# A change to a kernel

A Trainium2 kernel in Tile. Each change is traced through the code before it is run; then its result is given, and at the end why.

## The inputs

From the reference program:

~~~python
kernel_name = 'mk_cond_seq_d4_seqx_r4_7ec04a'
~~~

The reference program's inputs, by name, type and shape:

~~~text
x: float32 [4, 512, 256]
condB_gatescore: float32 [4]
itok_B_0_15: int32 [4]
itok_B_0_7: int32 [4]
itok_B_34_63: int32 [4]
fside_Bx16xSxS_0: float32 [4, 16, 512, 512]
mask_Bx1xSxS_bk0: bool [4, 1, 512, 512]
L0_cond_Wq: float32 [256, 256]
L0_cond_bq: float32 [256]
L0_cond_Wk: float32 [256, 256]
L0_cond_bk: float32 [256]
L0_cond_Wv: float32 [256, 256]
L0_cond_bv: float32 [256]
L0_cond_Wo: float32 [256, 256]
L0_cond_bo: float32 [256]
L0_cond_W1: float32 [256, 1024]
L0_cond_b1: float32 [1024]
L0_cond_W2: float32 [1024, 256]
L0_cond_b2: float32 [256]
L0_cond_gamma1: float32 [256]
L0_cond_beta1: float32 [256]
L0_cond_gamma2: float32 [256]
L0_cond_beta2: float32 [256]
L1_cond_down_W: float32 [64, 256]
L1_cond_down_b: float32 [64]
L1_cond_up_W: float32 [256, 64]
L1_cond_up_b: float32 [256]
L1_cond_expert_W: float32 [16, 64, 64]
L1_cond_expert_b: float32 [16, 64]
L1_cond_domain_emb: float32 [16, 64]
L1_cond_ln_gamma: float32 [256]
L1_cond_ln_beta: float32 [256]
L2_cond_Wi: float32 [8, 256, 1024]
L2_cond_bi: float32 [8, 1024]
L2_cond_Wo: float32 [8, 1024, 256]
L2_cond_bo: float32 [8, 256]
L2_cond_gamma: float32 [8, 256]
L2_cond_beta: float32 [8, 256]
L3_cond_W_ada: float32 [256, 512]
L3_cond_b_ada: float32 [512]
L3_cond_Wq: float32 [256, 256]
L3_cond_bq: float32 [256]
L3_cond_Wk: float32 [256, 256]
L3_cond_bk: float32 [256]
L3_cond_Wv: float32 [256, 256]
L3_cond_bv: float32 [256]
L3_cond_Wo: float32 [256, 256]
L3_cond_bo: float32 [256]
L3_cond_W1: float32 [256, 1024]
L3_cond_b1: float32 [1024]
L3_cond_W2: float32 [1024, 256]
L3_cond_b2: float32 [256]
L3_cond_g2: float32 [256]
L3_cond_beta2: float32 [256]
~~~

## The kernel

This version passes the check below.

~~~python
import math
from contextlib import ExitStack
import numpy as np
import concourse.bass as bass
import concourse.tile as tile
from concourse import mybir
from concourse.masks import make_identity
from concourse._compat import with_exitstack
F32 = mybir.dt.float32
F32R = mybir.dt.float32r
BF16 = mybir.dt.bfloat16
I32 = mybir.dt.int32
U8 = mybir.dt.uint8
AF = mybir.ActivationFunctionType
ALU = mybir.AluOpType
AX = mybir.AxisListType
B, T, D, H, DH, FF = 4, 512, 256, 16, 16, 1024
P = 128
NT = T // P
KT = D // P
FC = FF // P
A = 64
NEG = -1.0e30
MARKS = []
@with_exitstack
def kernel_body(ctx, tc, I, out):
    nc = tc.nc
    sb = ctx.enter_context(tc.tile_pool(name="sb", bufs=1))
    psp = ctx.enter_context(tc.tile_pool(name="psp", bufs=1, space=bass.MemoryType.PSUM))
    drp = ctx.enter_context(tc.tile_pool(name="drp", bufs=1, space=bass.MemoryType.DRAM))
    cnt = [0]
    MARKS.clear()
    def mark(l):
        MARKS.append((nc.get_next_instruction_name(), l))
    def uid(s):
        cnt[0] += 1
        return f"{s}_{cnt[0]}"
    def st(shape, dt, tag, bufs=1):
        return sb.tile(shape, dt, tag=tag, name=uid(tag), bufs=bufs)
    def pt(shape, tag, bufs):
        return psp.tile(shape, F32, tag=tag, name=uid(tag), bufs=bufs)
    def mm_bank():
        return pt([P, 512], "mm", 1)
    ident = st([P, P], F32, "ident")
    make_identity(nc, ident)
    negid = st([P, P], BF16, "negid")
    nc.scalar.mul(negid, ident, NEG)
    one1 = st([1, 1], F32, "one1")
    nc.gpsimd.memset(one1, 1.0)
    mhalf = st([P, NT], F32, "mhalf")
    nc.gpsimd.memset(mhalf, -0.5)
    cmask = st([P, T], BF16, "cmask")
    nc.gpsimd.memset(cmask, 0.0)
    nc.gpsimd.affine_select(
        cmask[:, T - P :], cmask[:, T - P :], [[-1, P]], ALU.is_ge, NEG, base=0, channel_multiplier=1
    )
    def col_load(src, n, tag):
        t = st([P, n], F32, tag)
        nc.sync.dma_start(t, src.rearrange("(n p) -> p n", p=P))
        return t
    def row_bcast(src, n, tag, bufs=1):
        t = st([P, n], F32, tag, bufs)
        nc.sync.dma_start(t, src.partition_broadcast(P))
        return t
    def split(hi, lo, src):
        nc.vector.tensor_copy(hi, src)
        nc.vector.tensor_tensor(lo, src, hi.bitcast(F32), ALU.subtract)
    def dh(ap):
        return ap.rearrange("p (h d) -> p d h", d=DH)
    def mm3(o, l, r, start, stop):
        nc.tensor.matmul(o, l[0], r[0], start=start, stop=False)
        nc.tensor.matmul(o, l[0], r[1], start=False, stop=False)
        nc.tensor.matmul(o, l[1], r[0], start=False, stop=stop)
    def sl(pair, *idx):
        return tuple(t[idx] for t in pair)
    def load_w(src, k, n, tag, gamma=None, scale=None, hook=None, perm=False):
        raw = st([P, 2048], F32, "stage", 3)
        rv = raw[:, : k * n].rearrange("p (k n) -> p k n", n=n)
        nc.sync.dma_start(rv, src)
        if perm:
            raw2 = st([P, 2048], F32, "stage", 3)
            rv2 = raw2[:, : k * n].rearrange("p (k n) -> p k n", n=n)
            for kk in range(k):
                nc.vector.tensor_copy(rv2[:, kk].rearrange("p (d h) -> p d h", d=DH), dh(rv[:, kk]))
            rv = rv2
        if hook is not None:
            hook(rv)
        if gamma is not None:
            for kk in range(k):
                nc.vector.tensor_scalar(
                    rv[:, kk], rv[:, kk], gamma[:, kk : kk + 1], 1.0 if scale is None else scale, ALU.mult, ALU.mult
                )
        elif scale is not None:
            nc.vector.tensor_scalar(rv, rv, scale, None, ALU.mult)
        hi = st([P, k, n], F32R, tag + "h")
        lo = st([P, k, n], F32R, tag + "l")
        split(hi, lo, rv)
        return hi, lo
    def fold_cols(rv, k, n, beta, bias_row, tag, scale=None, perm=False):
        m = n // P
        br = st([1, n], F32, "brow", 1)
        nc.sync.dma_start(br, bias_row.rearrange("(o n) -> o n", o=1))
        if perm:
            br2 = st([1, n], F32, "g", 2)
            nc.vector.tensor_copy(br2.rearrange("p (d h) -> p d h", d=DH), dh(br))
            br = br2
        ps = mm_bank()
        for f in range(m):
            fs = slice(f * P, (f + 1) * P)
            nc.tensor.matmul(ps[:, f : f + 1], br[:, fs], one1, start=True, stop=beta is None)
            if beta is not None:
                for kk in range(k):
                    nc.tensor.matmul(
                        ps[:, f : f + 1], rv[:, kk, fs], beta[:, kk : kk + 1], start=False, stop=kk == k - 1
                    )
        o = st([P, m], F32, tag)
        nc.vector.tensor_scalar(o, ps[:, :m], 1.0 if scale is None else scale, None, ALU.mult)
        return o
    def fold_row(rv, k, beta, bias_b, tag):
        ps = mm_bank()
        for kk in range(k):
            nc.tensor.matmul(
                ps[:, :D], beta[:, kk : kk + 1].to_broadcast([P, P]), rv[:, kk, :], start=kk == 0, stop=kk == k - 1
            )
        o = st([P, D], F32, tag)
        nc.vector.tensor_tensor(o, ps[:, :D], bias_b, ALU.add)
        return o
    def ln_stats(x, eps):
        s6 = st([P, NT, 6], F32, "s6", 2)
        mv = st([P, NT, 2], F32, "mv", 3)
        for i in range(NT):
            nc.vector.bn_stats(s6[:, i], x[:, i])
            nc.vector.bn_aggr(mv[:, i], s6[:, i])
        ve = st([P, NT], F32, "ve", 2)
        nc.vector.tensor_scalar(ve, mv[:, :, 1], eps, None, ALU.add)
        rs = st([P, NT], F32, "rs", 3)
        nc.gpsimd.tensor_tensor(rs, ve, mhalf, ALU.pow)
        return mv, rs
    def ln_plain(x, eps):
        mv, rs = ln_stats(x, eps)
        h = st([P, NT, D], F32, "act", 2)
        for i in range(NT):
            nc.gpsimd.tensor_scalar(h[:, i], x[:, i], mv[:, i, 0:1], rs[:, i : i + 1], ALU.subtract, ALU.mult)
        return h
    def ln_affine(h, x, eps, gam, bet):
        mv, rs = ln_stats(x, eps)
        for i in range(NT):
            nc.vector.scalar_tensor_tensor(h[:, i], x[:, i], mv[:, i, 0:1], gam, ALU.subtract, ALU.mult)
            nc.vector.scalar_tensor_tensor(h[:, i], h[:, i], rs[:, i : i + 1], bet, ALU.mult, ALU.add)
    def trans_split(h):
        hi = st([P, KT, T], F32R, "hTh", 2)
        lo = st([P, KT, T], F32R, "hTl", 2)
        for k in range(KT):
            ps = mm_bank()
            for i in range(NT):
                nc.tensor.transpose(ps[:, i * P : (i + 1) * P], h[:, i, k * P : (k + 1) * P], ident)
            nc.scalar.copy(hi[:, k], ps)
            nc.vector.tensor_tensor(lo[:, k], ps, hi[:, k].bitcast(F32), ALU.subtract)
        return hi, lo
    vaug = []
    for j in range(2):
        v = st([P, NT, 18, 17], F32, f"vaug{j}")
        nc.gpsimd.memset(v, 0.0)
        nc.gpsimd.memset(v[:, :, 0:16, 16:17], 1.0)
        vaug.append(v)
    vcount = [0]
    def qkv(hT, W):
        scr = []
        for n, (w, bcol) in enumerate(((W["q"], W["bq"]), (W["k"], W["bk"]))):
            s = drp.tile([3, D, T], BF16, tag=f"scr{n}", name=uid("scr"), bufs=2)
            for f in range(KT):
                ps = mm_bank()
                for k in range(KT):
                    mm3(ps, sl(w, slice(None), k, slice(f * P, (f + 1) * P)), sl(hT, slice(None), k), k == 0, k == KT - 1)
                hml = st([P, 3, T], BF16, "qk", 1)
                r1 = st([P, T], F32, "g", 2)
                nc.scalar.activation(hml[:, 0], ps, AF.Identity, bias=bcol[:, f : f + 1])
                nc.vector.scalar_tensor_tensor(r1, ps, bcol[:, f : f + 1], hml[:, 0], ALU.add, ALU.subtract)
                nc.gpsimd.tensor_scalar(hml[:, 1], r1, 1.0, None, ALU.mult)
                nc.vector.tensor_tensor(hml[:, 2], r1, hml[:, 1], ALU.subtract)
                nc.sync.dma_start(s[:, f * P : (f + 1) * P, :].rearrange("c p t -> p c t"), hml)
            scr.append(s)
        va = vaug[vcount[0] % 2]
        vcount[0] += 1
        for i in range(NT):
            ps = mm_bank()
            for k in range(KT):
                mm3(ps[:, :D], sl(hT, slice(None), k, slice(i * P, (i + 1) * P)), sl(W["v"], slice(None), k), k == 0, k == KT - 1)
            nc.scalar.copy(va[:, i, 0:16, 0:16], ps[:, :D].rearrange("p (h d) -> p h d", d=DH))
        return scr[0], scr[1], va
    def attention(qkva, W, causal, bias=None, mask=None):
        qs, ks, va = qkva
        vflat = va.rearrange("p i h e -> p i (h e)")
        ctxt = st([P, NT, D], F32, "ctx", 1)
        for f in range(KT):
            qst = st([96, 8, T], BF16, "qst", 1)
            kst = st([96, 8, T], BF16, "kst", 1)
            qv, kv = (z.rearrange("c (d h) t -> (c d) h t", h=H)[:, 8 * f : 8 * f + 8] for z in (qs, ks))
            for r0, c in ((0, 0), (16, 0), (32, 0), (48, 1), (64, 1), (80, 2)):
                nc.sync.dma_start(qst[r0 : r0 + 16], qv[16 * c : 16 * c + 16])
            for r0, n in ((0, 48), (48, 32), (80, 16)):
                nc.sync.dma_start(kst[r0 : r0 + n], kv[:n])
            for gg in range(2):
                g = 2 * f + gg
                av = pt([P, 512], "av", 1)
                for i in range(NT):
                    nk = i + 1 if causal else NT
                    sc = st([P, 4, T], F32, "stage", 3)
                    if bias is not None:
                        nc.sync.dma_start(
                            sc, bias[4 * g : 4 * g + 4, i * P : (i + 1) * P, :].rearrange("h q k -> q h k")
                        )
                    mx = st([P, 4], F32, "mx", 4)
                    PT = st([P, 4, NT, P], F32, "PT", 2)
                    for hh in range(4):
                        h8 = 4 * gg + hh
                        ps = pt([P, 512], "s", 2)
                        if mask is not None:
                            nc.tensor.matmul(ps, negid, mask[:, i], start=True, stop=False)
                        nc.tensor.matmul(
                            ps[:, : nk * P],
                            qst[:, h8, i * P : (i + 1) * P],
                            kst[:, h8, : nk * P],
                            start=mask is None, stop=True,
                        )
                        add = cmask[:, (NT - nk) * P :] if causal else sc[:, hh]
                        nc.vector.tensor_tensor_reduce(
                            sc[:, hh, : nk * P], ps[:, : nk * P], add, -1.0, 3.0e38, ALU.add, ALU.min,
                            accum_out=mx[:, hh : hh + 1],
                        )
                        nc.gpsimd.tensor_scalar(
                            sc[:, hh, : nk * P], sc[:, hh, : nk * P], -1.0, mx[:, hh : hh + 1], ALU.mult, ALU.add
                        )
                        pp = pt([P, 512], "pt", 2)
                        for c in range(nk):
                            nc.tensor.transpose(pp[:, c * P : (c + 1) * P], sc[:, hh, c * P : (c + 1) * P], ident)
                        nc.scalar.activation(PT[:, hh, :nk].rearrange("p c q -> p (c q)"), pp[:, : nk * P], AF.Exp)
                    for c in range(nk):
                        for hh in range(4):
                            h = 4 * g + hh
                            nc.tensor.matmul(
                                av[32 * hh : 32 * hh + 32, i * P : (i + 1) * P],
                                vflat[:, c, 17 * h : 17 * h + 32],
                                PT[:, hh, c],
                                start=c == 0, stop=c == nk - 1, tile_position=(0, 32 * hh),
                            )
                avs = st([P, T], F32, "avs", 1)
                nc.scalar.copy(avs, av)
                ps = pt([P, 512], "pt", 2)
                for i in range(NT):
                    nc.tensor.transpose(ps[:, i * P : (i + 1) * P], avs[:, i * P : (i + 1) * P], ident)
                pv = ps.rearrange("p (i h e) -> p i h e", i=NT, h=4)
                rc = st([P, NT, 4, 1], F32, "rc", 2)
                nc.vector.reciprocal(rc, pv[:, :, :, 16:17])
                for i in range(NT):
                    nc.vector.tensor_tensor(
                        ctxt[:, i, 64 * g : 64 * g + 64].rearrange("p (h d) -> p h d", d=DH),
                        pv[:, i, :, 0:16],
                        rc[:, i].to_broadcast([P, 4, DH]),
                        ALU.mult,
                    )
        return ctxt
    def proj_tok(lT, w, i, k_list):
        ps = mm_bank()
        n = len(k_list)
        for x, k in enumerate(k_list):
            mm3(ps[:, :D], sl(lT, slice(None), k, slice(i * P, (i + 1) * P)), sl(w, slice(None), k), x == 0, x == n - 1)
        return ps[:, :D]
    def ffn(hT, w1, w2, b1, kind):
        acc = [pt([P, 2, D], "acc", 2) for _ in range(2)]
        for c in range(FC):
            ps = mm_bank()
            cs = slice((c % 4) * P, (c % 4 + 1) * P)
            for k in range(KT):
                mm3(ps, sl(w1[c // 4], slice(None), k, cs), sl(hT, slice(None), k), k == 0, k == KT - 1)
            g = st([P, T], F32, "g", 2)
            if kind == "gelu":
                nc.scalar.activation(g, ps, AF.Gelu, bias=b1[:, c : c + 1])
            else:
                nc.scalar.activation(g, ps, AF.Tanh, bias=b1[1][:, c : c + 1], scale=0.851)
                nc.gpsimd.tensor_scalar(g, g, 1.0, 1.0, ALU.mult, ALU.add)
                nc.vector.scalar_tensor_tensor(g, ps, b1[0][:, c : c + 1], g, ALU.add, ALU.mult)
            gh = st([P, T], F32R, "gh", 2)
            gl = st([P, T], F32R, "gl", 2)
            nc.scalar.copy(gh, g)
            nc.vector.tensor_tensor(gl, g, gh.bitcast(F32), ALU.subtract)
            wh, wl = w2[c // 4][0][:, c % 4], w2[c // 4][1][:, c % 4]
            for i in range(NT):
                o = acc[i // 2][:, i % 2]
                ts_ = slice(i * P, (i + 1) * P)
                first, last = c == 0 and i % 2 == 0, c == FC - 1
                nc.tensor.matmul(o, gh[:, ts_], wh, start=first, stop=False, skip_group_check=True)
                nc.tensor.matmul(o, gh[:, ts_], wl, start=False, stop=False, skip_group_check=True)
                nc.tensor.matmul(o, gl[:, ts_], wh, start=False, stop=last, skip_group_check=True)
        return acc
    w2d = lambda a, k: a.rearrange("(k p) n -> p k n", p=P)
    W0 = {}
    def prep_attn(pre, Wd, gamma, beta):
        mark("prep")
        bo = row_bcast(I[f"{pre}_bo"], D, "g", 2)
        r = {}
        for c, sc in (("q", 0.25), ("k", None), ("v", None)):
            def hook(rv):
                r["b"] = fold_cols(rv, KT, D, beta, I[f"{pre}_b{c}"], f"A_fb{c}", sc, c != "v")
            Wd[c] = load_w(w2d(I[f"{pre}_W{c}"], KT), KT, D, f"A_W{c}", gamma, sc, hook, c != "v")
            Wd["b" + c] = r["b"]
        bvf = r["b"]
        def hooko(rv):
            r["o"] = fold_row(rv, KT, bvf, bo, "A_fbo")
        Wd["o"] = load_w(w2d(I[f"{pre}_Wo"], KT), KT, D, "A_Wo", None, None, hooko)
        Wd["bo"] = r["o"]
    def load_ffn(src1, src2, gamma, hook=None, scale2=None):
        w1, w2 = [], []
        for n in range(2):
            raw = st([P, 2048], F32, "stage", 3)
            rv = raw[:, :1024].rearrange("p (k n) -> p k n", n=FF // 2)
            nc.sync.dma_start(rv, src1[:, :, n * 512 : n * 512 + 512])
            if hook is not None:
                hook(rv, n)
            if gamma is not None:
                for k in range(KT):
                    nc.vector.tensor_scalar(rv[:, k], rv[:, k], gamma[:, k : k + 1], None, ALU.mult)
            w1.append((st([P, KT, FF // 2], F32R, "F1h", 3), st([P, KT, FF // 2], F32R, "F1l", 3)))
            split(*w1[-1], rv)
            r2 = raw[:, 1024:].rearrange("p (k n) -> p k n", n=D)
            nc.sync.dma_start(r2, src2[:, 4 * n : 4 * n + 4])
            if scale2 is not None:
                nc.vector.tensor_scalar(r2, r2, scale2, None, ALU.mult)
            w2.append((st([P, FC // 2, D], F32R, "F2h", 2), st([P, FC // 2, D], F32R, "F2l", 2)))
            split(*w2[-1], r2)
        return w1, w2
    def prep_ffn(pre, Wd, gamma, beta, sig):
        mark("prep")
        b1 = col_load(I[f"{pre}_b1"], FC, "F_b1")
        def hook(rv, n):
            ps = mm_bank()
            for f in range(4):
                for kk in range(KT):
                    nc.tensor.matmul(
                        ps[:, f : f + 1], rv[:, kk, f * P : (f + 1) * P], beta[:, kk : kk + 1],
                        start=kk == 0, stop=kk == KT - 1,
                    )
            nc.vector.tensor_tensor(b1[:, 4 * n : 4 * n + 4], ps[:, :4], b1[:, 4 * n : 4 * n + 4], ALU.add)
        Wd["w1"], Wd["w2"] = load_ffn(
            w2d(I[f"{pre}_W1"], KT), w2d(I[f"{pre}_W2"], FC), gamma, hook, 0.5 if sig else None
        )
        if sig:
            b17 = st([P, FC], F32, "F_b17")
            nc.vector.tensor_scalar(b17, b1, 0.851, None, ALU.mult)
            Wd["b1"] = (b1, b17)
        else:
            Wd["b1"] = b1
        Wd["b2"] = row_bcast(I[f"{pre}_b2"], D, "F_b2")
    X, XA, Q, C = {}, {}, {}, {}
    gate = row_bcast(I["condB_gatescore"], B, "gate")
    def l0_pre(b):
        mark(f"l0pre.{b}")
        x = st([P, NT, D], F32, "X", 4)
        nc.sync.dma_start(x, I["x"][b].rearrange("(i p) d -> p i d", p=P))
        h = ln_plain(x, 1e-5)
        hT = trans_split(h)
        X[b] = x
        Q[b] = qkv(hT, W0)
    def l0_att(b):
        mark(f"l0att.{b}")
        C[b] = attention(Q[b], W0, True)
    def l0_post(b):
        mark(f"wo.{b}")
        x, c = X[b], C[b]
        cT = trans_split(c)
        x1 = st([P, NT, D], F32, "act", 2)
        for i in range(NT):
            ps = proj_tok(cT, W0["o"], i, range(KT))
            nc.vector.tensor_tensor(x1[:, i], ps, W0["bo"], ALU.add)
            nc.gpsimd.tensor_tensor(x1[:, i], x[:, i], x1[:, i], ALU.add)
        XA[b] = x1
    def l0_ffn(b):
        mark(f"l0_ffn.{b}")
        x, x1 = X[b], XA[b]
        hT = trans_split(ln_plain(x1, 1e-5))
        for i in range(NT):
            nc.gpsimd.tensor_tensor(x1[:, i], x1[:, i], x[:, i], ALU.subtract)
            nc.gpsimd.tensor_tensor(x1[:, i], x1[:, i], W0["b2"], ALU.add)
        acc = ffn(hT, W0["w1"], W0["w2"], W0["b1"], "gelu")
        for i in range(NT):
            nc.vector.tensor_tensor(x1[:, i], acc[i // 2][:, i % 2], x1[:, i], ALU.add)
            nc.vector.scalar_tensor_tensor(x[:, i], x1[:, i], gate[:, b : b + 1], x[:, i], ALU.mult, ALU.add)
    W1 = {}
    def prep_l1():
        mark("prep")
        raw = st([P, 2048], F32, "stage", 3)
        dw = raw[:A, :D]
        nc.sync.dma_start(dw, I["L1_cond_down_W"])
        ps = mm_bank()
        for k in range(KT):
            nc.tensor.transpose(ps[:, k * A : (k + 1) * A], dw[:, k * P : (k + 1) * P], ident[:A, :A])
        dwt = st([P, KT, A], F32, "g", 2)
        nc.scalar.copy(dwt, ps[:, : KT * A].rearrange("p (k a) -> p k a", a=A))
        W1["down"] = (st([P, KT, A], F32R, "dwh"), st([P, KT, A], F32R, "dwl"))
        split(*W1["down"], dwt)
        raw = st([P, 2048], F32, "stage", 3)
        uw = raw[:, : KT * A].rearrange("p (k a) -> p k a", a=A)
        nc.sync.dma_start(uw, I["L1_cond_up_W"].rearrange("(k p) a -> p k a", p=P))
        ps = mm_bank()
        for k in range(KT):
            nc.tensor.transpose(ps[:A, k * P : (k + 1) * P], uw[:, k], ident)
        uwt = st([A, D], F32, "g", 2)
        nc.scalar.copy(uwt, ps[:A, :D])
        W1["up"] = (st([A, D], F32R, "uwh"), st([A, D], F32R, "uwl"))
        split(*W1["up"], uwt)
        db = st([A, 1], F32, "db")
        nc.sync.dma_start(db, I["L1_cond_down_b"].rearrange("(a o) -> a o", o=1))
        W1["db"] = db
        W1["ub"] = row_bcast(I["L1_cond_up_b"], D, "ub")
        W1["g"] = row_bcast(I["L1_cond_ln_gamma"], D, "l1g")
        W1["be"] = row_bcast(I["L1_cond_ln_beta"], D, "l1b")
        ids = st([A, B], I32, "ids")
        nc.sync.dma_start(ids, I["itok_B_0_15"].partition_broadcast(A))
        idf = st([A, B], F32, "idf")
        nc.vector.tensor_copy(idf, ids)
        ge = st([A, B], F32, "ge")
        nc.vector.tensor_scalar(ge, idf, 0.0, None, ALU.is_ge)
        val = st([A, B], F32, "val")
        nc.vector.tensor_scalar(val, idf, 15.0, None, ALU.is_le)
        nc.vector.tensor_tensor(val, val, ge, ALU.mult)
        inv = st([A, B], F32, "inv")
        nc.vector.tensor_scalar(inv, val, -1.0, 1.0, ALU.mult, ALU.add)
        idc = st([1, B], I32, "idc")
        nc.vector.tensor_scalar(idc, ids[0:1], 0, 15, ALU.max, ALU.min)
        W1["ex"] = []
        for b in range(B):
            rv = nc.sync.value_load(idc[0:1, b : b + 1], min_val=0, max_val=15)
            ew = st([A, A], F32, "ew", 2)
            nc.sync.dma_start(ew, I["L1_cond_expert_W"][bass.ds(rv, 1)].rearrange("e o a -> (e o) a"))
            eb = st([A, 2], F32, "eb", 2)
            nc.sync.dma_start(eb[:, 0:1], I["L1_cond_expert_b"][bass.ds(rv, 1)].rearrange("e a -> a e"))
            nc.sync.dma_start(eb[:, 1:2], I["L1_cond_domain_emb"][bass.ds(rv, 1)].rearrange("e a -> a e"))
            ps = mm_bank()
            nc.tensor.transpose(ps[:A, :A], ew, ident[:A, :A])
            we = st([A, A], F32, "we", 2)
            nc.vector.tensor_scalar(we, ident[:A, :A], inv[:, b : b + 1], None, ALU.mult)
            nc.vector.scalar_tensor_tensor(we, ps[:A, :A], val[:, b : b + 1], we, ALU.mult, ALU.add)
            pair = (st([A, A], F32R, f"weh{b}"), st([A, A], F32R, f"wel{b}"))
            split(*pair, we)
            bb = st([A, 1], F32, f"ebb{b}")
            nc.vector.scalar_tensor_tensor(bb, eb[:, 0:1], val[:, b : b + 1], eb[:, 1:2], ALU.mult, ALU.add)
            W1["ex"].append((pair, bb))
    def l1(b):
        mark(f"l1.{b}")
        x = X[b]
        xT = trans_split(x)
        ps = mm_bank()
        for k in range(KT):
            mm3(ps[:A], sl(W1["down"], slice(None), k), sl(xT, slice(None), k), k == 0, k == KT - 1)
        g = st([P, T], F32, "g", 2)
        nc.scalar.activation(g[:A], ps[:A], AF.Gelu, bias=W1["db"])
        gh = st([P, T], F32R, "gh", 2)
        gl = st([P, T], F32R, "gl", 2)
        split(gh[:A], gl[:A], g[:A])
        pair, bb = W1["ex"][b]
        ps = mm_bank()
        mm3(ps[:A], pair, (gh[:A], gl[:A]), True, True)
        gh2 = st([P, T], F32R, "gh", 2)
        gl2 = st([P, T], F32R, "gl", 2)
        nc.scalar.activation(gh2[:A], ps[:A], AF.Identity, bias=bb)
        nc.vector.scalar_tensor_tensor(gl2[:A], ps[:A], bb, gh2[:A].bitcast(F32), ALU.add, ALU.subtract)
        xr = st([P, NT, D], F32, "act", 2)
        for i in range(NT):
            nc.gpsimd.tensor_tensor(xr[:, i], x[:, i], W1["ub"], ALU.add)
            ps = mm_bank()
            ts_ = slice(i * P, (i + 1) * P)
            mm3(ps[:, :D], (gh2[:A, ts_], gl2[:A, ts_]), W1["up"], True, True)
            nc.vector.tensor_tensor(xr[:, i], ps[:, :D], xr[:, i], ALU.add)
        ln_affine(x, xr, 1e-5, W1["g"], W1["be"])
    W2 = {}
    def prep_l2_idx():
        ids = st([1, B], I32, "ids2")
        nc.sync.dma_start(ids, I["itok_B_0_7"].rearrange("(o b) -> o b", o=1))
        nc.vector.tensor_scalar(ids, ids, 0, 7, ALU.max, ALU.min)
        W2["ids"] = ids
    def l2(b):
        mark(f"l2.{b}")
        x = X[b]
        rv = nc.sync.value_load(W2["ids"][0:1, b : b + 1], min_val=0, max_val=7)
        dsl = bass.ds(rv, 1)
        w1, w2 = load_ffn(
            I["L2_cond_Wi"][dsl].rearrange("e (k p) n -> p (e k) n", p=P),
            I["L2_cond_Wo"][dsl].rearrange("e (k p) n -> p (e k) n", p=P),
            None,
        )
        b1 = st([P, FC], F32, "E_b1", 2)
        nc.sync.dma_start(b1, I["L2_cond_bi"][dsl].rearrange("e (n p) -> p (e n)", p=P))
        rows = st([P, 3, D], F32, "E_rows", 1)
        for n, nm in enumerate(("bo", "gamma", "beta")):
            nc.sync.dma_start(rows[:, n], I[f"L2_cond_{nm}"][dsl].rearrange("e d -> (e d)").partition_broadcast(P))
        xT = trans_split(x)
        acc = ffn(xT, w1, w2, b1, "gelu")
        xr = st([P, NT, D], F32, "act", 2)
        for i in range(NT):
            nc.gpsimd.tensor_tensor(xr[:, i], x[:, i], rows[:, 0], ALU.add)
            nc.vector.tensor_tensor(xr[:, i], acc[i // 2][:, i % 2], xr[:, i], ALU.add)
        ln_affine(x, xr, 1e-12, rows[:, 1], rows[:, 2])
    W3 = {}
    half = D // 2
    freqs = np.exp(np.arange(half, dtype=np.float32) * np.float32(-math.log(10000.0) / (half - 1))).astype(np.float32)
    def prep_ada():
        mark("prep")
        fr = st([P, 1], F32, "fr")
        io = st([P, 1], F32, "io")
        nc.sync.dma_start(fr, I["freqs"].rearrange("(p o) -> p o", o=1))
        ids = st([P, B], I32, "ids3")
        nc.sync.dma_start(ids, I["itok_B_34_63"].partition_broadcast(P))
        tf = st([P, B], F32, "tf")
        nc.vector.tensor_copy(tf, ids)
        q0 = st([P, B], F32, "q0")
        qh = st([P, B], BF16, "q0h")
        ql = st([P, B], F32, "q0l")
        nc.vector.tensor_scalar(q0, tf, 0.01, None, ALU.mult)
        nc.vector.tensor_copy(qh, q0)
        nc.vector.tensor_tensor(ql, q0, qh, ALU.subtract)
        nc.vector.scalar_tensor_tensor(tf, qh, -100.0, tf, ALU.mult, ALU.add)
        nc.vector.scalar_tensor_tensor(tf, ql, -100.0, tf, ALU.mult, ALU.add)
        nc.vector.scalar_tensor_tensor(tf, tf, 0.01, q0, ALU.mult, ALU.add)
        nc.vector.tensor_scalar(tf, tf, 4000.0, None, ALU.mult)
        e = st([P, B], F32, "e3")
        nc.vector.tensor_scalar(e, tf, fr, None, ALU.mult)
        s = st([P, 2, B], F32, "s3")
        ni = st([P, B], I32, "ni")
        nf = st([P, B], F32, "nf")
        y = st([P, B], F32, "y3")
        C1 = 6.28125
        C2 = float(np.float32(2 * math.pi - C1))
        C3 = float(2 * math.pi - C1 - float(np.float32(2 * math.pi - C1)))
        for n in range(2):
            nc.vector.tensor_scalar(y, e, 1.0 / (2 * math.pi), 0.25 * n, ALU.mult, ALU.add)
            nc.vector.tensor_copy(ni, y)
            nc.vector.tensor_copy(nf, ni)
            nc.vector.scalar_tensor_tensor(y, nf, -C1, e, ALU.mult, ALU.add)
            nc.vector.scalar_tensor_tensor(y, nf, -C2, y, ALU.mult, ALU.add)
            nc.vector.scalar_tensor_tensor(y, nf, -C3, y, ALU.mult, ALU.add)
            if n:
                nc.vector.tensor_scalar(y, y, math.pi / 2, None, ALU.add)
            nc.vector.tensor_scalar(nf, y, math.pi, -2 * math.pi, ALU.is_gt, ALU.mult)
            nc.vector.tensor_tensor(y, y, nf, ALU.add)
            nc.vector.tensor_scalar(nf, y, -math.pi, 2 * math.pi, ALU.is_lt, ALU.mult)
            nc.vector.tensor_tensor(y, y, nf, ALU.add)
            nc.vector.tensor_scalar(y, y, 3.14159, -3.14159, ALU.min, ALU.max)
            nc.scalar.activation(s[:, n], y, AF.Sin)
        th = st([P, 2, B], F32, "th3")
        nc.scalar.activation(th, s, AF.Tanh, scale=0.5)
        nc.vector.tensor_scalar(th, th, 0.5, 0.5, ALU.mult, ALU.add)
        nc.vector.tensor_tensor(s, s, th, ALU.mult)
        W3["emb"] = s
    def ada(b):
        raw = st([P, 2048], F32, "stage", 3)
        wa = raw[:, : KT * 2 * D].rearrange("p (k n) -> p k n", n=2 * D)
        nc.sync.dma_start(wa, w2d(I["L3_cond_W_ada"], KT))
        bb = raw[:, 1024:1536]
        nc.sync.dma_start(bb, I["L3_cond_b_ada"].partition_broadcast(P))
        ps = mm_bank()
        for k in range(KT):
            nc.tensor.matmul(ps, W3["emb"][:, k, b : b + 1].to_broadcast([P, P]), wa[:, k], start=k == 0, stop=k == KT - 1)
        ss = st([P, 2, D], F32, "ss", 1)
        nc.vector.tensor_tensor(ss.rearrange("p n d -> p (n d)"), ps, bb, ALU.add)
        nc.vector.tensor_scalar(ss[:, 0], ss[:, 0], 1.0, None, ALU.add)
        return ss
    def l3_pre(b):
        mark(f"l3pre.{b}")
        ss = ada(b)
        x = X[b]
        ln_affine(x, x, 1e-5, ss[:, 0], ss[:, 1])
        hT = trans_split(x)
        Q[b] = qkv(hT, W3)
    def l3_att(b):
        mark(f"l3att.{b}")
        m8 = st([P, NT, T // 4], I32, "qk", 1)
        nc.sync.dma_start(m8, I["mask_Bx1xSxS_bk0"][b, 0].rearrange("(i p) k -> p i k", p=P))
        mk = st([P, NT, T], BF16, "mk", 1)
        nc.vector.tensor_copy(mk.rearrange("p i k -> p (i k)"), m8.rearrange("p i k -> p (i k)").bitcast(U8))
        C[b] = attention(Q[b], W3, False, I["fside_Bx16xSxS_0"][b], mk)
    def l3_post(b):
        mark(f"wo.{b}")
        x, c = X[b], C[b]
        cT = trans_split(c)
        for i in range(NT):
            nc.gpsimd.tensor_tensor(x[:, i], x[:, i], W3["bo"], ALU.add)
            ps = proj_tok(cT, W3["o"], i, range(KT))
            nc.vector.tensor_tensor(x[:, i], ps, x[:, i], ALU.add)
    def l3_ffn(b):
        mark(f"l3_ffn.{b}")
        x = X[b]
        hT = trans_split(ln_plain(x, 1e-5))
        acc = ffn(hT, W3["w1"], W3["w2"], W3["b1"], "sig")
        for i in range(NT):
            nc.gpsimd.tensor_tensor(x[:, i], x[:, i], W3["b2"], ALU.add)
            nc.vector.tensor_tensor(x[:, i], acc[i // 2][:, i % 2], x[:, i], ALU.add)
            nc.sync.dma_start(out[b, i * P : (i + 1) * P, :], x[:, i])
    cols = {k: col_load(I[k], KT, k) for k in (
        "L0_cond_gamma1", "L0_cond_beta1", "L0_cond_gamma2", "L0_cond_beta2", "L3_cond_g2", "L3_cond_beta2")}
    prep_attn("L0_cond", W0, cols["L0_cond_gamma1"], cols["L0_cond_beta1"])
    l0_pre(0)
    l0_att(0)
    l0_pre(1)
    prep_ffn("L0_cond", W0, cols["L0_cond_gamma2"], cols["L0_cond_beta2"], False)
    prep_ada()
    prep_l1()
    prep_l2_idx()
    l0_att(1)
    l0_post(0)
    l0_ffn(0)
    l0_pre(2)
    l0_att(2)
    l0_post(1)
    l0_ffn(1)
    l0_pre(3)
    l0_att(3)
    l0_post(2)
    l0_ffn(2)
    l0_post(3)
    prep_attn("L3_cond", W3, None, None)
    l0_ffn(3)
    l1(0)
    l2(0)
    l3_pre(0)
    for b in range(B):
        l3_att(b)
        if b < B - 1:
            l1(b + 1)
            l2(b + 1)
            l3_pre(b + 1)
        else:
            prep_ffn("L3_cond", W3, cols["L3_cond_g2"], cols["L3_cond_beta2"], True)
        l3_post(b)
    for b in range(B):
        l3_ffn(b)
_INS = [
    "x", "condB_gatescore", "itok_B_0_15", "itok_B_0_7", "itok_B_34_63", "fside_Bx16xSxS_0", "mask_Bx1xSxS_bk0",
    *[f"L0_cond_{n}" for n in ("Wq", "bq", "Wk", "bk", "Wv", "bv", "Wo", "bo", "W1", "b1", "W2", "b2",
                               "gamma1", "beta1", "gamma2", "beta2")],
    *[f"L1_cond_{n}" for n in ("down_W", "down_b", "up_W", "up_b", "expert_W", "expert_b", "domain_emb",
                               "ln_gamma", "ln_beta")],
    *[f"L2_cond_{n}" for n in ("Wi", "bi", "Wo", "bo", "gamma", "beta")],
    *[f"L3_cond_{n}" for n in ("W_ada", "b_ada", "Wq", "bq", "Wk", "bk", "Wv", "bv", "Wo", "bo", "W1", "b1",
                               "W2", "b2", "g2", "beta2")],
]
def kernel(**inputs):
    import concourse.bacc as bacc
    from concourse.bass_utils import run_bass_kernel_spmd
    nc = bacc.Bacc("TRN2", target_bir_lowering=False, num_devices=1)
    half = D // 2
    arrays = {n: np.ascontiguousarray(inputs[n]) for n in _INS}
    arrays["mask_Bx1xSxS_bk0"] = arrays["mask_Bx1xSxS_bk0"].view(np.int32)
    arrays["freqs"] = np.exp(
        np.arange(half, dtype=np.float32) * np.float32(-math.log(10000.0) / (half - 1))
    ).astype(np.float32)
    I = {}
    feed = {}
    for n, a in arrays.items():
        feed[f"in_{n}_dram"] = a
        I[n] = nc.dram_tensor(f"in_{n}_dram", a.shape, mybir.dt.from_np(a.dtype), kind="ExternalInput").ap()
    out = nc.dram_tensor("out_0_dram", (B, T, D), F32, kind="ExternalOutput").ap()
    with tile.TileContext(nc) as tc:
        kernel_body(tc, I, out)
    r = run_bass_kernel_spmd(nc, [feed], core_ids=[0])
    return r.results[0]["out_0_dram"]
~~~

## The check

Each version is built for the chip and then run in the instruction-level simulator with its race detector on. The run must end, and the outputs must be finite and agree with the reference within bounds. A version can fail by a data race, a semaphore race, a deadlock, NaN or inf, wrong values, a read of memory that it has not written, or a refusal by the build. The simulator fills memory that was never written with NaN and refuses most reads of bytes that still belong to an earlier tile. Tile gives a tile its slot at its first write; tiles of one tag take their slots in the order in which the code first writes them, while other ready work may be reordered; a deadlock over slots is found when the kernel is built. The race detector takes semaphore waits and drains, with what follows from them, as order. Queue order serves between TensorE's matmuls and transposes, except in the row-tile case below; on another engine it does not order a compute instruction's write after an earlier compute instruction's read, whatever the distance. It also counts as data races, when nothing orders them, two engines on one PSUM bank and 32-partition quadrant, reads included; two matmuls from different row tiles of one tiling mode into one bank and quadrant; and two Pool instructions in which different Q7 cores both read or both write the same 16 partitions, the cores being counted from each operand's start partition. A wait on an engine's compute instruction covers its earlier compute instructions. Most reads of SBUF or PSUM bytes last written under another tensor's name are refused, padding included.

## Change 1, to the kernel above

~~~diff
--- before.py
+++ after.py
@@ -74,11 +74,11 @@
     def sl(pair, *idx):
         return tuple(t[idx] for t in pair)
     def load_w(src, k, n, tag, gamma=None, scale=None, hook=None, perm=False):
-        raw = st([P, 2048], F32, "stage", 3)
+        raw = st([P, 1024], F32, "wst", 2)
         rv = raw[:, : k * n].rearrange("p (k n) -> p k n", n=n)
         nc.sync.dma_start(rv, src)
         if perm:
-            raw2 = st([P, 2048], F32, "stage", 3)
+            raw2 = st([P, 1024], F32, "wst", 2)
             rv2 = raw2[:, : k * n].rearrange("p (k n) -> p k n", n=n)
             for kk in range(k):
                 nc.vector.tensor_copy(rv2[:, kk].rearrange("p (d h) -> p d h", d=DH), dh(rv[:, kk]))
@@ -98,7 +98,7 @@
         return hi, lo
     def fold_cols(rv, k, n, beta, bias_row, tag, scale=None, perm=False):
         m = n // P
-        br = st([1, n], F32, "brow", 1)
+        br = st([1, n], F32, "g", 2)
         nc.sync.dma_start(br, bias_row.rearrange("(o n) -> o n", o=1))
         if perm:
             br2 = st([1, n], F32, "g", 2)
@@ -205,15 +205,20 @@
                 av = pt([P, 512], "av", 1)
                 for i in range(NT):
                     nk = i + 1 if causal else NT
-                    sc = st([P, 4, T], F32, "stage", 3)
-                    if bias is not None:
-                        nc.sync.dma_start(
-                            sc, bias[4 * g : 4 * g + 4, i * P : (i + 1) * P, :].rearrange("h q k -> q h k")
-                        )
+                    scs = []
+                    for hp in range(2):
+                        sc2 = st([P, 2, T], F32, "stage", 5)
+                        if bias is not None:
+                            h0 = 4 * g + 2 * hp
+                            nc.sync.dma_start(sc2, bias[h0 : h0 + 2, i * P : (i + 1) * P, :].rearrange("h q k -> q h k"))
+                        scs += [sc2[:, 0], sc2[:, 1]]
                     mx = st([P, 4], F32, "mx", 4)
-                    PT = st([P, 4, NT, P], F32, "PT", 2)
+                    PTs = []
                     for hh in range(4):
                         h8 = 4 * gg + hh
+                        sc = scs[hh]
+                        PT = st([P, NT, P], F32, "PT", 6)
+                        PTs.append(PT)
                         ps = pt([P, 512], "s", 2)
                         if mask is not None:
                             nc.tensor.matmul(ps, negid, mask[:, i], start=True, stop=False)
@@ -223,25 +228,25 @@
                             kst[:, h8, : nk * P],
                             start=mask is None, stop=True,
                         )
-                        add = cmask[:, (NT - nk) * P :] if causal else sc[:, hh]
+                        add = cmask[:, (NT - nk) * P :] if causal else sc
                         nc.vector.tensor_tensor_reduce(
-                            sc[:, hh, : nk * P], ps[:, : nk * P], add, -1.0, 3.0e38, ALU.add, ALU.min,
+                            sc[:, : nk * P], ps[:, : nk * P], add, -1.0, 3.0e38, ALU.add, ALU.min,
                             accum_out=mx[:, hh : hh + 1],
                         )
                         nc.gpsimd.tensor_scalar(
-                            sc[:, hh, : nk * P], sc[:, hh, : nk * P], -1.0, mx[:, hh : hh + 1], ALU.mult, ALU.add
+                            sc[:, : nk * P], sc[:, : nk * P], -1.0, mx[:, hh : hh + 1], ALU.mult, ALU.add
                         )
                         pp = pt([P, 512], "pt", 2)
                         for c in range(nk):
-                            nc.tensor.transpose(pp[:, c * P : (c + 1) * P], sc[:, hh, c * P : (c + 1) * P], ident)
-                        nc.scalar.activation(PT[:, hh, :nk].rearrange("p c q -> p (c q)"), pp[:, : nk * P], AF.Exp)
+                            nc.tensor.transpose(pp[:, c * P : (c + 1) * P], sc[:, c * P : (c + 1) * P], ident)
+                        nc.scalar.activation(PT[:, :nk].rearrange("p c q -> p (c q)"), pp[:, : nk * P], AF.Exp)
                     for c in range(nk):
                         for hh in range(4):
                             h = 4 * g + hh
                             nc.tensor.matmul(
                                 av[32 * hh : 32 * hh + 32, i * P : (i + 1) * P],
                                 vflat[:, c, 17 * h : 17 * h + 32],
-                                PT[:, hh, c],
+                                PTs[hh][:, c],
                                 start=c == 0, stop=c == nk - 1, tile_position=(0, 32 * hh),
                             )
                 avs = st([P, T], F32, "avs", 1)
@@ -274,15 +279,18 @@
             for k in range(KT):
                 mm3(ps, sl(w1[c // 4], slice(None), k, cs), sl(hT, slice(None), k), k == 0, k == KT - 1)
             g = st([P, T], F32, "g", 2)
+            gh = st([P, T], F32R, "gh", 2)
+            gl = st([P, T], F32R, "gl", 2)
             if kind == "gelu":
                 nc.scalar.activation(g, ps, AF.Gelu, bias=b1[:, c : c + 1])
+                nc.scalar.activation(gh, ps, AF.Gelu, bias=b1[:, c : c + 1])
             else:
+                z = st([P, T], F32, "z", 1)
                 nc.scalar.activation(g, ps, AF.Tanh, bias=b1[1][:, c : c + 1], scale=0.851)
+                nc.scalar.activation(z, ps, AF.Identity, bias=b1[0][:, c : c + 1])
                 nc.gpsimd.tensor_scalar(g, g, 1.0, 1.0, ALU.mult, ALU.add)
-                nc.vector.scalar_tensor_tensor(g, ps, b1[0][:, c : c + 1], g, ALU.add, ALU.mult)
-            gh = st([P, T], F32R, "gh", 2)
-            gl = st([P, T], F32R, "gl", 2)
-            nc.scalar.copy(gh, g)
+                nc.vector.tensor_tensor(g, z, g, ALU.mult)
+                nc.scalar.copy(gh, g)
             nc.vector.tensor_tensor(gl, g, gh.bitcast(F32), ALU.subtract)
             wh, wl = w2[c // 4][0][:, c % 4], w2[c // 4][1][:, c % 4]
             for i in range(NT):
@@ -312,8 +320,8 @@
     def load_ffn(src1, src2, gamma, hook=None, scale2=None):
         w1, w2 = [], []
         for n in range(2):
-            raw = st([P, 2048], F32, "stage", 3)
-            rv = raw[:, :1024].rearrange("p (k n) -> p k n", n=FF // 2)
+            raw = st([P, 1024], F32, "wst", 2)
+            rv = raw.rearrange("p (k n) -> p k n", n=FF // 2)
             nc.sync.dma_start(rv, src1[:, :, n * 512 : n * 512 + 512])
             if hook is not None:
                 hook(rv, n)
@@ -322,7 +330,8 @@
                     nc.vector.tensor_scalar(rv[:, k], rv[:, k], gamma[:, k : k + 1], None, ALU.mult)
             w1.append((st([P, KT, FF // 2], F32R, "F1h", 3), st([P, KT, FF // 2], F32R, "F1l", 3)))
             split(*w1[-1], rv)
-            r2 = raw[:, 1024:].rearrange("p (k n) -> p k n", n=D)
+            raw = st([P, 1024], F32, "wst", 2)
+            r2 = raw.rearrange("p (k n) -> p k n", n=D)
             nc.sync.dma_start(r2, src2[:, 4 * n : 4 * n + 4])
             if scale2 is not None:
                 nc.vector.tensor_scalar(r2, r2, scale2, None, ALU.mult)
@@ -388,7 +397,7 @@
     W1 = {}
     def prep_l1():
         mark("prep")
-        raw = st([P, 2048], F32, "stage", 3)
+        raw = st([P, 1024], F32, "wst", 2)
         dw = raw[:A, :D]
         nc.sync.dma_start(dw, I["L1_cond_down_W"])
         ps = mm_bank()
@@ -398,7 +407,7 @@
         nc.scalar.copy(dwt, ps[:, : KT * A].rearrange("p (k a) -> p k a", a=A))
         W1["down"] = (st([P, KT, A], F32R, "dwh"), st([P, KT, A], F32R, "dwl"))
         split(*W1["down"], dwt)
-        raw = st([P, 2048], F32, "stage", 3)
+        raw = st([P, 1024], F32, "wst", 2)
         uw = raw[:, : KT * A].rearrange("p (k a) -> p k a", a=A)
         nc.sync.dma_start(uw, I["L1_cond_up_W"].rearrange("(k p) a -> p k a", p=P))
         ps = mm_bank()
@@ -552,15 +561,15 @@
         nc.vector.tensor_tensor(s, s, th, ALU.mult)
         W3["emb"] = s
     def ada(b):
-        raw = st([P, 2048], F32, "stage", 3)
+        raw = st([P, 1024], F32, "wst", 2)
         wa = raw[:, : KT * 2 * D].rearrange("p (k n) -> p k n", n=2 * D)
         nc.sync.dma_start(wa, w2d(I["L3_cond_W_ada"], KT))
-        bb = raw[:, 1024:1536]
+        bb = st([P, 2 * D], F32, "g", 2)
         nc.sync.dma_start(bb, I["L3_cond_b_ada"].partition_broadcast(P))
         ps = mm_bank()
         for k in range(KT):
             nc.tensor.matmul(ps, W3["emb"][:, k, b : b + 1].to_broadcast([P, P]), wa[:, k], start=k == 0, stop=k == KT - 1)
-        ss = st([P, 2, D], F32, "ss", 1)
+        ss = st([P, 2, D], F32, "z", 1)
         nc.vector.tensor_tensor(ss.rearrange("p n d -> p (n d)"), ps, bb, ALU.add)
         nc.vector.tensor_scalar(ss[:, 0], ss[:, 0], 1.0, None, ALU.add)
         return ss
~~~

### Trace

1. The hunks, in order.
- `load_w`: `raw` and `raw2` move from tag "stage" ([P,2048], 3 slots) to a new tag "wst" ([P,1024], 2 slots).
- `fold_cols`: `br` moves from "brow" (1 slot) to "g" (2 slots), which `br2` already uses.
- `attention`: `sc` becomes two [P,2,T] tiles per `i` on "stage" with 5 slots; `PT` becomes one [P,NT,P] tile per head with 6 slots.
- `attention`, second hunk: indices follow the new shapes.
- `ffn`: the gelu path writes `gh` by a second activation from `ps`; the sig path adds `z` (tag "z", 1 slot).
- `load_ffn`, two hunks: `rv` and `r2` get separate "wst" tiles.
- `prep_l1`, two hunks: both `raw` move to "wst".
- `ada`: `raw` moves to "wst", `bb` to "g", `ss` to "z".

2. Tag "g" in `prep_attn`. The function opens with `bo = row_bcast(I[f"{pre}_bo"], D, "g", 2)`. Its DMA is the first write of a "g" tile in the kernel, so `bo` takes slot 0. Its only reader is `nc.vector.tensor_tensor(o, ps[:, :D], bias_b, ALU.add)` in `fold_row`, called from `hooko` as `fold_row(rv, KT, bvf, bo, "A_fbo")`. Slot 0 stays taken until that add ends.

3. The old sequence on "g". For q, `br` sat in "brow" and `br2` took slot 1, released after the matmuls `nc.tensor.matmul(ps[:, f : f + 1], br[:, fs], one1, ...)`. For k the same followed. For v `perm` is `c != "v"`, False, so no `br2` exists. At most `bo` and one `br2` were live, which two slots hold.

4. The new sequence for c = "q", `perm` True. `br = st([1, n], F32, "g", 2)` is written by `nc.sync.dma_start(br, bias_row...)` and takes slot 1. Then `br2 = st([1, n], F32, "g", 2)` is first written by `nc.vector.tensor_copy(br2.rearrange(...), dh(br))`. This instruction needs a slot for `br2`. Can either slot be free by then?
- Slot 1 holds `br`, and the copy itself is the reader of `br`. The slot is released only after the copy, so it cannot serve the copy's output.
- Slot 0 holds `bo`, released only after the add in `fold_row`.

5. Can `fold_row` be moved ahead of q's copy, as ready work? It reads `bvf`, the "A_fbv" tile from `fold_cols` for v. That call needs v's `br`, also on "g". Tiles of one tag are first written in code order: `bo`, `br`(q), `br2`(q), `br`(k), `br2`(k), `br`(v). So `br`(v) comes after `br2`(q), and both slots are occupied in any case.

6. A second chain gives the same result. `mm_bank()` is `pt([P, 512], "mm", 1)`, a single slot. The `ps` of `fold_cols` for q is written first, by a matmul that reads `br2`; the `ps` of `fold_row` is fourth in that tag's order. The add that frees `bo` reads that fourth `ps`.

7. The cycle in full: the copy into `br2`(q) waits for a "g" slot; slot 1 waits for that copy; slot 0 waits for the add in `fold_row`; the add waits for its matmuls, which wait for `bvf` and for the "mm" slot; both wait for `br2`(q). Could `bo` take its slot later? Code writes `bo` first among "g" tiles, so it is in place before `br`(q). Three "g" tiles must be live at once with two slots, on every schedule. This is a deadlock over slots, found at build, in the first `prep_attn("L0_cond", ...)`. The call for "L3_cond" has the same shape.

8. Tag "wst" in `load_w`. With k = 2, n = 256 the view is 512 of 1024 columns. For q, `raw` and `raw2` fill both slots; `raw` is released after the two permuting copies, `raw2` after the hook and `split`. Two live tiles fit two slots. `raw2` outlives the hook, so it is caught behind the cycle of step 7 but adds none.

9. Tag "wst" in `load_ffn`. `rv` is 2 × 512 = 1024 columns, `r2` is 4 × 256 = 1024; both fill their tile by DMA before a read. A tile is held until its `split` finds slots in "F1h"/"F1l" (3) or "F2h"/"F2l" (2). In `l2(b+1)` those are freed by the earlier `ffn`, which uses no "wst" tile. For L3's `prep_ffn` they are freed by `ffn` in `l2(3)`, traced earlier. No cycle arises here. In `prep_l1`, `raw[:A, :D]` and `raw[:, :128]` lie within 1024 columns.

10. Space per partition. Before: "stage" 3 × 8 KiB = 24, "PT" 2 × 8 = 16, "brow" 1, "ss" 2, in all 43 KiB. After: "stage" 5 × 4 = 20, "wst" 2 × 4 = 8, "PT" 6 × 2 = 12, "z" 2, in all 42 KiB. The total falls by 1 KiB, so a refusal for space does not come first. All remaining "stage" tiles use 5 slots, and all "wst" tiles 2.

11. Attention. Per `i` two `sc2` tiles and four `PT` tiles are live. The four `PTs` must all exist for the `av` matmuls: 4 of 6 slots. For g = 3, hp = 1, `h0` = 14 and `bias[14:16]` ends at head 16. `scs` is ordered heads 4g, 4g+1, 4g+2, 4g+3, matching `hh`. In the causal case i = 0 gives nk = 1: the reduce writes `sc[:, :128]`, and the Pool op and transpose read only that. `PTs[hh][:, c]` with c < nk lies in `PT[:, :nk]`, written by the Exp. At i = 3 all 512 columns are written. These reads are covered.

12. `ffn`. In the gelu path two ScalarE activations read `ps` in sequence on one engine, so no two engines meet on the bank. `gh` is float32r written by ScalarE, as `gh2` is in `l1` by an activation with bias; `gl = g - gh` remains the residual. In the sig path `z = ps + b1[0]` and `g = tanh + 1`, so `z * g` equals the former product. The VectorE multiply has two SBUF inputs, both starting at partition 0. Its VectorE read of `ps` is gone, and no manual waits go with it.

13. `ada`. `wa` uses 2 × 512 = 1024 columns, the whole "wst" tile. `bb` is [P,512] fp32, 2 KiB, the size of a "g" slot, and is released after the add into `ss`. `ss` on "z" is released after `ln_affine` in `l3_pre(b)`; the last is `l3_pre(3)`, traced before any `l3_ffn` creates `z`. One slot suffices.

14. Weighing. The other hunks keep shapes, coverage and slot counts sound, and space shrinks. The move of `br` onto "g" demands `bo`, `br` and `br2` together in two slots, with a closed cycle that no ordering opens. It is certain and arises while the kernel is built, before any instruction runs in the simulator. The forecast is a deadlock over the slots of tag "g", reported by the build.

Verdict before the run: it deadlocks (chance of passing: 3 in 100).

### Result

The version deadlocked.

~~~text
DeadlockException: Deadlock detected!
Tile g_19_109 (needed by I-110, InstTensorCopy from kernel.py::105) is waiting for a slot of tag 'g' of pool 'sb' (bufs=2); all of that tag's slots are held by g_15_100, g_18_107.
Tile wst_25_128 (needed by I-129, InstTensorCopy from kernel.py::84) is waiting for a slot of tag 'wst' of pool 'sb' (bufs=2); all of that tag's slots are held by wst_17_104, wst_24_126.
Tile we_426_1548 (needed by I-1549, InstTensorScalarPtr from kernel.py::450) is waiting for a slot of tag 'we' of pool 'sb' (bufs=2); all of that tag's slots are held by we_412_1498, we_419_1523.
Tile ew_423_1541 (needed by I-1542, InstDMACopy from kernel.py::443) is waiting for a slot of tag 'ew' of pool 'sb' (bufs=2); all of that tag's slots are held by ew_409_1491, ew_416_1516.
Tile F_b1_3017_12789 (needed by I-12790, InstDMACopy from kernel.py::59) is waiting for a slot of tag 'F_b1' of pool 'sb' (bufs=1); all of that tag's slots are held by F_b1_360_1333.
Tile F_b2_3033_12843 (needed by I-12844, InstDMACopy from kernel.py::63) is waiting for a slot of tag 'F_b2' of pool 'sb' (bufs=1); all of that tag's slots are held by F_b2_375_1383.
If the tiles on a line above must be live at the same time, raise bufs= for their tag or give some of them another tag.
  line 671, in kernel: with tile.TileContext(nc) as tc:
~~~

## Trying a fix

Steps 4 to 7 found this fault: the message's g_19_109, needed by I-110, is q's `br2`, and its holders g_15_100 and g_18_107 are `bo` and `br`. `br` needs a slot outside "g"; tag "z" is free during `prep_attn` and adds no space.

~~~diff
--- before.py
+++ after.py
@@ -99,5 +99,5 @@
     def fold_cols(rv, k, n, beta, bias_row, tag, scale=None, perm=False):
         m = n // P
-        br = st([1, n], F32, "g", 2)
+        br = st([1, n], F32, "z", 1)
         nc.sync.dma_start(br, bias_row.rearrange("(o n) -> o n", o=1))
         if perm:
~~~

With `br` on "z", only `bo` and one `br2` share "g". Each `br` ends at its copy or, for v, at its matmuls, before the next one. Both `prep_attn` calls precede the first `ss`, so one "z" slot suffices, and a 1 KiB row fits its 2 KiB, leaving the total at 42 KiB. The new "wst", "stage" and "PT" uses fit their slots in code order. The remaining risk is a build or value fault that the deadlock hid. Chance of passing: 88 in 100.

The patched version passed the check.

The pass confirms that `br` on "z" lets the build finish, and that outputs agree and no race was reported in the simulator; the patched version was not run on a chip. The patch cures the fault and keeps "brow" removed. As on "brow" before the change, successive rows take turns in one slot. Moving `bo` off "g" would be another place to mend, untested. No run tested the other hunks alone.

## Why change 1 failed

The rule comes from the code and the message: an instruction cannot take its output's slot from a tile that it still reads, and a tile loaded early keeps its slot until its late reader ends. Before the change `br` had the one slot of "brow", so in `prep_attn` tag "g" held only `bo` and one `br2`, which `bufs=2` covers.

On a chip. The build stops while the instructions are being ordered, so no program exists and nothing reaches a chip.

The trace in hindsight. Steps 4 to 7 decided the case and hold: the message names the copy and the two holders that step 4 counted. Its 'wst' line agrees with step 8, where `raw2` is caught behind the cycle. The sums of step 10 recount to 43 and 42 KiB. Step 12 closed the float32r write to `gh` on a likeness to `gh2`, and the failing version stopped at the build before that could be tested. The patched version keeps that write and the attention and `ada` hunks of steps 11 and 13, and it passed with them.

To carry over. When a change moves a tile onto an existing pool tag, list the tiles of that tag live at each first write, counting the source of a copy into the same tag and any tile loaded early and read late, and compare the count with `bufs`. A larger count deadlocks unless the last use of one of the holders can run before that first write.
